# Ordering of the FFN-stage steps across engines, the router's PSUM placement and the output-store semaphore in a three-stage software-pipelined mLSTM cross-attention + MoE-LoRA kernel

A Trainium2 kernel in raw Bass, reviewed for correctness before it was run.

## The reference

~~~python
import numpy as np
import jax
import jax.numpy as jnp
def _softmax(x, axis=-1):
    return jax.nn.softmax(x, axis=axis)
def _gelu(x):
    return jax.nn.gelu(x, approximate=True)
def _silu(x):
    return jax.nn.silu(x)
def _sigmoid(x):
    return jax.nn.sigmoid(x)
def _layernorm(x, axis=-1, eps=1e-05):
    m = jnp.mean(x, axis=axis, keepdims=True)
    v = jnp.var(x, axis=axis, keepdims=True)
    return (x - m) / jnp.sqrt(v + eps)
def _scatter_add(tgt, idx, src, axis=0):
    return tgt.at[idx].add(src)
def _segment_sum(src, seg, n):
    return jax.ops.segment_sum(src, seg, n)
kernel_name = 'mk_xattn_ffn_d1_seqx_r2_679473'
def setup_inputs(seed: int=0):
    np.random.seed(seed)
    _w = jnp.asarray
    def _rec_inputs():
        import jax
        import jax.numpy as jnp
        _rk = jax.random.key(seed)
        x = -0.0003929 + 0.9999 * jax.random.normal(jax.random.fold_in(_rk, 1), (32, 512, 512), jnp.float32)
        _lenS = 512 - jax.random.randint(jax.random.fold_in(_rk, 7), (32,), 0, max(1, 512 // 4) + 1, jnp.int32)
        _lenS2 = 512 - jax.random.randint(jax.random.fold_in(_rk, 8), (32,), 0, max(1, 512 // 4) + 1, jnp.int32)
        _ctx_1024P = jax.random.normal(jax.random.fold_in(_rk, 11), (32, 16, 512), jnp.float32)
        _ctx_1024c = jax.random.dirichlet(jax.random.fold_in(_rk, 511), 0.3 * jnp.ones((16,), jnp.float32), (32, 512))
        _ctx_1024t = jnp.einsum('bsk,bkd->bsd', _ctx_1024c, _ctx_1024P)
        _ctx_1024t = _ctx_1024t * jax.lax.rsqrt(jnp.mean(jnp.square(_ctx_1024t)) + 1e-12) * 0.953939
        ctx_1024 = 2.81802e-05 + 1.00001 * (_ctx_1024t + 0.3 * jax.random.normal(jax.random.fold_in(_rk, 611), (32, 512, 512), jnp.float32))
        itok_SxS2_0_2016 = jax.random.randint(jax.random.fold_in(_rk, 12), (512, 512), 0, 2017, jnp.int32)
        return (x, ctx_1024, itok_SxS2_0_2016)
    x, ctx_1024, itok_SxS2_0_2016 = _rec_inputs()
    def _L0_xattn_setup():
        import jax, jax.numpy as jnp
        import numpy as np
        B, S, DIM, NH = (128, 64, 512, 8)
        DH = DIM // NH
        EPS = 1e-06
        LN_EPS = 1e-05
        def _make_hops(n):
            hops = np.zeros((n, n), dtype=np.int64)
            cur = 1
            for i in range(n):
                for j in range(i + 1, n):
                    hops[i, j] = cur
                    hops[j, i] = cur
                    cur += 1
            return (hops, cur)
        def _mlstm_forward(q, k, v, igate_w, igate_b, fgate_w, fgate_b, rpe, ln_w, ln_b, hops):
            Bq, Sq, _ = q.shape
            pos_emb = rpe[hops]
            gate_in = jnp.concatenate([q, k, v], axis=-1)
            ig = gate_in @ igate_w.T + igate_b
            fg = gate_in @ fgate_w.T + fgate_b
            ig = jnp.transpose(ig, (0, 2, 1))
            fg = jnp.transpose(fg, (0, 2, 1))
            qh = q.reshape(Bq, Sq, NH, DH).transpose(0, 2, 1, 3)
            kh = k.reshape(Bq, Sq, NH, DH).transpose(0, 2, 1, 3)
            vh = v.reshape(Bq, Sq, NH, DH).transpose(0, 2, 1, 3)
            log_f = jax.nn.log_sigmoid(fg)
            csum = jnp.cumsum(log_f, axis=-1)
            csum = jnp.concatenate([jnp.zeros((Bq, NH, 1), csum.dtype), csum], axis=-1)
            lfm = csum[:, :, :, None] - csum[:, :, None, :]
            ltr = jnp.tril(jnp.ones((Sq, Sq), dtype=bool))
            log_fg_matrix = jnp.where(ltr, lfm[:, :, 1:, 1:], -jnp.inf)
            log_D = log_fg_matrix + ig[:, :, None, :]
            max_log_D = jnp.max(log_D, axis=-1, keepdims=True)
            D = jnp.exp(log_D - max_log_D)
            k_scaled = kh / np.sqrt(DH).astype(np.float32)
            pe = pos_emb.reshape(Sq, Sq, NH, DH)
            k_hop = jnp.einsum('bhvc,vmhc->bhvm', qh, pe)
            qk = jnp.einsum('bhsd,bhtd->bhst', qh, k_scaled)
            C = (qk + k_hop) * D
            normalizer = jnp.maximum(jnp.abs(jnp.sum(C, axis=-1, keepdims=True)), jnp.exp(-max_log_D))
            Cn = C / (normalizer + EPS)
            h = Cn @ vh
            mu = jnp.mean(h, axis=-1, keepdims=True)
            var = jnp.mean(jnp.square(h - mu), axis=-1, keepdims=True)
            hn = (h - mu) / jnp.sqrt(var + LN_EPS)
            w = (1.0 + ln_w).reshape(NH, DH)
            b = ln_b.reshape(NH, DH)
            hn = hn * w[None, :, None, :] + b[None, :, None, :]
            return hn.transpose(0, 2, 1, 3).reshape(Bq, Sq, DIM)
        key = jax.random.key(seed)
        ks = jax.random.split(key, 8)
        hops_np, curnum = _make_hops(S)
        return {'q': jax.random.normal(ks[0], (B, S, DIM), dtype=jnp.float32), 'k': jax.random.normal(ks[1], (B, S, DIM), dtype=jnp.float32), 'v': jax.random.normal(ks[2], (B, S, DIM), dtype=jnp.float32), 'igate_w': jax.random.normal(ks[3], (NH, 3 * DIM), dtype=jnp.float32) * 0.02, 'igate_b': jax.random.normal(ks[4], (NH,), dtype=jnp.float32) * 0.1, 'fgate_w': jax.random.normal(ks[5], (NH, 3 * DIM), dtype=jnp.float32) * 0.02, 'fgate_b': jnp.linspace(3.0, 6.0, NH, dtype=jnp.float32), 'rpe': jax.random.normal(ks[6], (curnum, DIM), dtype=jnp.float32) * 0.02, 'ln_w': jax.random.normal(ks[7], (DIM,), dtype=jnp.float32) * 0.1, 'ln_b': jnp.zeros((DIM,), dtype=jnp.float32), 'hops': jnp.asarray(hops_np)}
    _L0_xattn_all = _L0_xattn_setup()
    _L0_xattn_in = {k: v for k, v in _L0_xattn_all.items() if k in ('igate_w', 'igate_b', 'fgate_w', 'fgate_b', 'rpe', 'ln_w', 'ln_b')}
    del _L0_xattn_all
    def _L0_ffn_setup():
        import jax, jax.numpy as jnp
        import numpy as np
        D_MODEL = 512
        D_OUT = 512
        RANK = 16
        NUM_TRUE = 8
        NUM_NULL = 2
        TOP_K = 2
        SCALING = 32.0 / 16.0
        key = jax.random.key(seed)
        ks = jax.random.split(key, 6)
        x = jax.random.normal(ks[0], (4, 2048, D_MODEL), dtype=jnp.float32)
        base_w = jax.random.normal(ks[1], (D_OUT, D_MODEL), dtype=jnp.float32) / np.sqrt(D_MODEL)
        base_b = jax.random.normal(ks[2], (D_OUT,), dtype=jnp.float32) * 0.01
        gate_w = jax.random.normal(ks[3], (NUM_TRUE + NUM_NULL, D_MODEL), dtype=jnp.float32) / np.sqrt(D_MODEL)
        lora_A = jax.random.normal(ks[4], (NUM_TRUE, RANK, D_MODEL), dtype=jnp.float32) / np.sqrt(D_MODEL)
        lora_B = jax.random.normal(ks[5], (NUM_TRUE, D_OUT, RANK), dtype=jnp.float32) * 0.01
        return {'x': x, 'base_w': base_w, 'base_b': base_b, 'gate_w': gate_w, 'lora_A': lora_A, 'lora_B': lora_B}
    _L0_ffn_all = _L0_ffn_setup()
    _L0_ffn_in = {k: v for k, v in _L0_ffn_all.items() if k in ('base_w', 'base_b', 'gate_w', 'lora_A', 'lora_B')}
    del _L0_ffn_all
    return {'x': x, 'ctx_1024': ctx_1024, 'itok_SxS2_0_2016': itok_SxS2_0_2016, 'L0_xattn_igate_w': _L0_xattn_in['igate_w'], 'L0_xattn_igate_b': _L0_xattn_in['igate_b'], 'L0_xattn_fgate_w': _L0_xattn_in['fgate_w'], 'L0_xattn_fgate_b': _L0_xattn_in['fgate_b'], 'L0_xattn_rpe': _L0_xattn_in['rpe'], 'L0_xattn_ln_w': _L0_xattn_in['ln_w'], 'L0_xattn_ln_b': _L0_xattn_in['ln_b'], 'L0_ffn_base_w': _L0_ffn_in['base_w'], 'L0_ffn_base_b': _L0_ffn_in['base_b'], 'L0_ffn_gate_w': _L0_ffn_in['gate_w'], 'L0_ffn_lora_A': _L0_ffn_in['lora_A'], 'L0_ffn_lora_B': _L0_ffn_in['lora_B']}
def reference(x, ctx_1024, itok_SxS2_0_2016, L0_xattn_igate_w, L0_xattn_igate_b, L0_xattn_fgate_w, L0_xattn_fgate_b, L0_xattn_rpe, L0_xattn_ln_w, L0_xattn_ln_b, L0_ffn_base_w, L0_ffn_base_b, L0_ffn_gate_w, L0_ffn_lora_A, L0_ffn_lora_B):
    import jax
    import jax.numpy as jnp
    def _L0_xattn_ref(q, k, v, igate_w, igate_b, fgate_w, fgate_b, rpe, ln_w, ln_b, hops):
        import jax, jax.numpy as jnp
        import numpy as np
        B, S, DIM, NH = (128, 64, 512, 8)
        DH = DIM // NH
        EPS = 1e-06
        LN_EPS = 1e-05
        def _make_hops(n):
            hops = np.zeros((n, n), dtype=np.int64)
            cur = 1
            for i in range(n):
                for j in range(i + 1, n):
                    hops[i, j] = cur
                    hops[j, i] = cur
                    cur += 1
            return (hops, cur)
        def _mlstm_forward(q, k, v, igate_w, igate_b, fgate_w, fgate_b, rpe, ln_w, ln_b, hops):
            Bq, Sq, _ = q.shape
            pos_emb = rpe[hops]
            gate_in = jnp.concatenate([q, k, v], axis=-1)
            ig = gate_in @ igate_w.T + igate_b
            fg = gate_in @ fgate_w.T + fgate_b
            ig = jnp.transpose(ig, (0, 2, 1))
            fg = jnp.transpose(fg, (0, 2, 1))
            qh = q.reshape(Bq, Sq, NH, DH).transpose(0, 2, 1, 3)
            kh = k.reshape(Bq, Sq, NH, DH).transpose(0, 2, 1, 3)
            vh = v.reshape(Bq, Sq, NH, DH).transpose(0, 2, 1, 3)
            log_f = jax.nn.log_sigmoid(fg)
            csum = jnp.cumsum(log_f, axis=-1)
            csum = jnp.concatenate([jnp.zeros((Bq, NH, 1), csum.dtype), csum], axis=-1)
            lfm = csum[:, :, :, None] - csum[:, :, None, :]
            ltr = jnp.tril(jnp.ones((Sq, Sq), dtype=bool))
            log_fg_matrix = jnp.where(ltr, lfm[:, :, 1:, 1:], -jnp.inf)
            log_D = log_fg_matrix + ig[:, :, None, :]
            max_log_D = jnp.max(log_D, axis=-1, keepdims=True)
            D = jnp.exp(log_D - max_log_D)
            k_scaled = kh / np.sqrt(DH).astype(np.float32)
            pe = pos_emb.reshape(Sq, Sq, NH, DH)
            k_hop = jnp.einsum('bhvc,vmhc->bhvm', qh, pe)
            qk = jnp.einsum('bhsd,bhtd->bhst', qh, k_scaled)
            C = (qk + k_hop) * D
            normalizer = jnp.maximum(jnp.abs(jnp.sum(C, axis=-1, keepdims=True)), jnp.exp(-max_log_D))
            Cn = C / (normalizer + EPS)
            h = Cn @ vh
            mu = jnp.mean(h, axis=-1, keepdims=True)
            var = jnp.mean(jnp.square(h - mu), axis=-1, keepdims=True)
            hn = (h - mu) / jnp.sqrt(var + LN_EPS)
            w = (1.0 + ln_w).reshape(NH, DH)
            b = ln_b.reshape(NH, DH)
            hn = hn * w[None, :, None, :] + b[None, :, None, :]
            return hn.transpose(0, 2, 1, 3).reshape(Bq, Sq, DIM)
        return _mlstm_forward(q, k, v, igate_w, igate_b, fgate_w, fgate_b, rpe, ln_w, ln_b, hops)
    def _L0_ffn_ref(x, base_w, base_b, gate_w, lora_A, lora_B):
        import jax, jax.numpy as jnp
        import numpy as np
        D_MODEL = 512
        D_OUT = 512
        RANK = 16
        NUM_TRUE = 8
        NUM_NULL = 2
        TOP_K = 2
        SCALING = 32.0 / 16.0
        xf = x.reshape(-1, x.shape[-1])
        logits = jnp.einsum('td,ed->te', xf, gate_w)
        probs = jax.nn.softmax(logits, axis=-1)
        weights, selected = jax.lax.top_k(probs, TOP_K)
        true_mask = (selected < NUM_TRUE).astype(weights.dtype)
        tw = weights * true_mask
        denom = tw.sum(axis=-1, keepdims=True)
        denom = jnp.where(denom > 0, denom, jnp.ones_like(denom))
        nw = tw / denom
        onehot = jax.nn.one_hot(selected, NUM_TRUE, dtype=nw.dtype)
        ew = jnp.einsum('tk,tke->te', nw, onehot)
        z = jnp.einsum('td,erd->ter', xf, lora_A)
        moe = jnp.einsum('ter,te,eor->to', z, ew, lora_B) * SCALING
        base = jnp.einsum('td,od->to', xf, base_w) + base_b
        out = (base + moe).reshape(x.shape[:-1] + (D_OUT,))
        return out
    x = x + _L0_xattn_ref(_layernorm(x, axis=-1), ctx_1024, ctx_1024, L0_xattn_igate_w, L0_xattn_igate_b, L0_xattn_fgate_w, L0_xattn_fgate_b, L0_xattn_rpe, L0_xattn_ln_w, L0_xattn_ln_b, itok_SxS2_0_2016)
    x = x + _L0_ffn_ref(_layernorm(x, axis=-1), L0_ffn_base_w, L0_ffn_base_b, L0_ffn_gate_w, L0_ffn_lora_A, L0_ffn_lora_B)
    return x
_drawn_inputs = setup_inputs
def setup_inputs(seed=0):
    import zlib
    import numpy as np
    out = dict(_drawn_inputs(seed))
    spreads = {'L0_xattn_ln_b': (0.0, 0.1)}
    factors = {'L0_xattn_igate_b': 64.0, 'L0_ffn_base_b': 8.0}
    for name, (base, spread) in spreads.items():
        noise = np.random.default_rng([zlib.crc32(name.encode()), seed]).standard_normal(out[name].shape)
        drawn = base * np.exp(spread * noise) if base else spread * noise
        out[name] = jnp.asarray(drawn.astype(out[name].dtype))
    for name, factor in factors.items():
        out[name] = (out[name] * factor).astype(out[name].dtype)
    return out
~~~

## The kernel before

This version deadlocked:

~~~text
DeadlockException: Deadlock detected!
simulate(): machine quiescent with 10 timeline(s) still parked — deadlock:
  core 0 I-11398: parked on SemWait { wait: SyncWait { sync_type: semaphore, id: 167, ant_name: Some("dve_a"), wait_mode: sem_ge_reg, wait_value: None, wait_reg: Some("SP_tmp_751") }, receive_overhead_ns: 0 }
  core 0 I-11667: parked on DeviceAcquire { device: Engine { engine: PE, component: WAIT_STAGE }, role: OTHER, parts: DeviceParts { mask: 65535, mode: 0 } }
  core 0 I-2261: parked on SemWait { wait: SyncWait { sync_type: semaphore, id: 175, ant_name: Some("dve_f"), wait_mode: sem_ge_reg, wait_value: None, wait_reg: Some("Pool_tmp_2258") }, receive_overhead_ns: 35 }
  core 0 I-2263: parked on DeviceAcquire { device: Engine { engine: Pool, component: WAIT_STAGE }, role: OTHER, parts: DeviceParts { mask: 65535, mode: 0 } }
  core 0 I-3707: parked on SemWait { wait: SyncWait { sync_type: semaphore, id: 178, ant_name: Some("pool_f"), wait_mode: sem_ge_reg, wait_value: None, wait_reg: Some("Activation_tmp_3704") }, receive_overhead_ns: 4 }
  core 0 I-6009: parked on SemWait { wait: SyncWait { sync_type: semaphore, id: 176, ant_name: Some("act_f"), wait_mode: sem_ge_reg, wait_value: None, wait_reg: Some("DVE_tmp_6005") }, receive_overhead_ns: 11 }
  core 0 I-9839: parked on DeviceAcquire { device: Engine { engine: PE, component: WAIT_STAGE }, role: OTHER, parts: DeviceParts { mask: 65535, mode: 0 } }
[cut]
~~~

Parts that the change does not touch are left out, as marked.

~~~python
from contextlib import ExitStack
import concourse.bass as bass
from concourse import mybir
P = 128
F32 = mybir.dt.float32
I32 = mybir.dt.int32
U32 = mybir.dt.uint32
ALU = mybir.AluOpType
ACT = mybir.ActivationFunctionType
AX_X = mybir.AxisListType.X
BANK = 512
LN_EPS = 1e-5
NORM_EPS = 1e-6
ROUTE_SCALING = 2.0
class Stage:
    BEFORE = 2
    def __init__(self, sem, steps):
        self.sem, self.steps = sem, list(steps)
        self.number = {s: n + 1 for n, s in enumerate(self.steps)}
        self.n = len(self.steps)
        self.at = 0
    def start(self, engine):
# ... lines 23 to 32 left out
def build(nc, x, ctxt, hops, igate_w, igate_b, fgate_w, fgate_b, rpe, ln_w, ln_b,
          base_w, base_b, gate_w, lora_A, lora_B, out):
    B, S, DIM = x.shape
    NH = igate_w.shape[0]
    DH = DIM // NH
    KT = DIM // P
    ST = S // P
    E_ALL = gate_w.shape[0]
    E, RANK = lora_A.shape[0], lora_A.shape[1]
    ER = E * RANK
    HPT = P // DH
    assert HPT == 2 and ER == P and B * HPT * 2 == P and ST == 4 and KT == 4
    VG = P // B
    SEG_GROUPS = P // VG
    GROUPS = S // VG
    FG = 32
    GR = FG + NH
    Q_OFF = {3: 0, 0: 512, 2: 640, 1: 1024}
    K_OFF = {0: 0, 1: 512, 3: 896, 2: 1024}
    K_BANKS = [[0], [1, 3], [2]]
    CAUSAL = P * ST * (ST + 1) // 2
    with ExitStack() as ctx:
        def sem(name):
            return ctx.enter_context(nc.semaphore(name))
        psum = ctx.enter_context(nc.psum_tensor("psum", [P, 8 * BANK], F32))
        ARENA = 51900
        arena = ctx.enter_context(nc.sbuf_tensor("arena", [P, ARENA], F32))
        top = [0]
        def place(n):
            top[0] += n
            assert top[0] <= ARENA, top[0]
            return arena[:, top[0] - n:top[0]]
        def bank(n, width=BANK):
            return psum[:, n * BANK:n * BANK + width]
        ident = place(P)
# ... lines 68 to 121 left out
        ffn_xT = place(DIM).rearrange("p (k s) -> p k s", k=KT)
        mixT = place(P)
        mix = place(P)
        out_tile = [place(DIM) for _ in range(2)]
        g_z, g_m, g_l, g_c, g_a = [place(S) for _ in range(5)]
        g_rows = place(S)
        statT = [place(ST * GR).rearrange("p (t g) -> p t g", t=ST) for _ in range(2)]
        row_sum = place(ST * NH).rearrange("p (t h) -> p t h", t=ST)
        rden = place(ST * NH).rearrange("p (t h) -> p t h", t=ST)
        head_mu = place(NH)
        head_rs = place(NH)
        f_stats = place(16)
        logits = place(E_ALL)
        probs = place(E_ALL)
        route = place(64)
        print("arena", top[0])
        hop_dram = [nc.dram_tensor(f"hop_products_{s}", (NH * B, P, P * (s + 1)), F32).ap() for s in range(ST)]
        a_dram = nc.dram_tensor("gate_rows", (B, NH, S), F32).ap()
        weights_loaded = sem("weights_loaded")
        gate_rows_zero = sem("gate_rows_zero")
        mgates_loaded = sem("mgates_loaded")
        pool_setup = sem("pool_setup")
        dve_setup = sem("dve_setup")
        pe_setup = sem("pe_setup")
        passed = {e: sem(f"waits_passed_{e}") for e in ("dve", "pool")}
        setup_evac = sem("setup_evac")
        x_group_loaded = [sem(f"x_group_loaded{i}") for i in range(2)]
        hop_stored = [sem(f"hop_stored{i}") for i in range(2)]
        dve_q = Stage(sem("dve_q"), ["stats", "mean", "norm"])
        pe_q = Stage(sem("pe_q"), ["turn"])
        act_q = Stage(sem("act_q"), ["ln", "rstd", "lo", "hi"])
# ... lines 153 to 211 left out
        act_a = Stage(sem("act_a"), act_a_steps)
        pool_a = Stage(sem("pool_a"), [("mask", h) for h in heads])
        LAYER = [0, 1, 3, 5]
        NORM = [1, 2, 4, 6]
        ROUTE = [2, 3, 5, 7]
        BASE = [3, 4, 6, 8]
        xr_loaded = [sem(f"xr_loaded{i}") for i in range(2)]
        out_stored = [sem(f"out_stored{i}") for i in range(2)]
        dve_f_steps, act_f_steps, pe_f_steps, pool_f_steps = [], [], [], []
        for h in range(NH + 1):
            for t in tiles:
                if ROUTE[t] == h:
                    dve_f_steps.append(("norm", t))
            for t in tiles:
                if LAYER[t] == h:
                    dve_f_steps += [(n, t) for n in ("sum", "mu", "sq_sum")]
                    act_f_steps.append(("square", t))
                    pool_f_steps += [(n, t) for n in ("x_b", "center", "scale", "weight")]
            for t in tiles:
                if NORM[t] == h:
                    dve_f_steps += [(n, t) for n in ("x1", "stats", "mean")]
                    pool_f_steps.append(("x1_b", t))
            b_now = [t for t in tiles if BASE[t] == h]
            r_now = [t for t in tiles if ROUTE[t] == h]
            for t in b_now:
                dve_f_steps.append(("out", t))
                act_f_steps.append(("mixT", t))
                pe_f_steps += [("mix", t), ("base", t)]
            for t in tiles:
                if LAYER[t] == h:
                    act_f_steps += [("head_ln", t), ("head_rs", t)]
            for t in r_now:
                dve_f_steps += [(n, t) for n in ("max", "shift", "rsum", "prob", "top", "where", "which", "first",
                                                 "both", "pick", "guard", "rpick", "weight", "mix")]
                act_f_steps.append(("xT", t))
                pe_f_steps += [("turn", t), ("route", t)]
            for t in tiles:
                if NORM[t] == h:
# ... lines 250 to 282 left out
        K_SCALE = float(DH) ** -0.5
        jobs.append(([mgate_sum[0:GR, k * P:(k + 1) * P] for k in range(KT)], GR, GR, gate_cT, 1.0 / K_SCALE, True))
        N_WEIGHTS = 16 * 10
# ... lines 286 to 325 left out
        def hop_copy(engine, copy, stages, s, g, k, par, o, part):
# ... lines 327 to 330 left out
            if o[0] == "turn":
                n = v * nmt + o[2]
                engine.wait_ge(pe_h[s].sem, pe_h[s].done(g, ("prod", (v - 2) % VG), 1 if v < 2 else 0))
                copy(rowsT[v % 2][:, :, o[2] * P:(o[2] + 1) * P],
                     bank(1 + n % 2).rearrange("p (k m) -> p k m", k=KT)).then_inc(stage.sem, stage.step(o))
            else:
                if v == 0:
                    engine.wait_ge(hop_stored[par], k * 32 + (SEG_GROUPS // 2 * s + 1) * 32)
                i = 1 - part
                width = P * nmt
                lo = (i * VG + v) * width
                copy(hop_out[par][:, lo:lo + width], bank(3 + 2 * (v % 2) + i, width)).then_inc(
                    stage.sem, stage.step(o))
        @block.sync
        def _(sp):
            for i in range(2):
                sp.sem_inc(hop_stored[i], 32)
            sp.dma_start(hops_raw.bitcast(I32).rearrange("p (t m) -> p t m", t=ST),
                         hops.rearrange("(t p) m -> p t m", p=P)).then_inc(weights_loaded, 16)
            sp.dma_start(base_raw, base_o).then_inc(weights_loaded, 16)
            sp.dma_start(lora_a_raw, lora_A.rearrange("e r d -> (e r) d")).then_inc(weights_loaded, 16)
            sp.dma_start(gate_raw[0:E_ALL, :], gate_w[:, :]).then_inc(weights_loaded, 16)
            for t in range(KT):
                sp.dma_start(lora_b_raw[:, t, :, :],
                             lora_B.rearrange("e (t o) r -> t o e r", t=KT)[t]).then_inc(weights_loaded, 16)
            sp.dma_start(ln_w1, ln_w.partition_broadcast(P)).then_inc(weights_loaded, 16)
            sp.dma_start(ln_b_all, ln_b.partition_broadcast(P)).then_inc(weights_loaded, 16)
            sp.wait_ge(gate_rows_zero, 1)
            n = 0
            for dst, src in ((mgate_raw[0:NH, :], igate_w[:, :]), (mgate_raw[FG:GR, :], fgate_w[:, :]),
                             (ig_b[0:NH, :], igate_b.rearrange("(h o) -> h o", o=1)),
                             (fg_b[FG:GR, :], fgate_b.rearrange("(h o) -> h o", o=1)),
                             (base_b_all, base_b.partition_broadcast(P))):
                sp.dma_start(dst, src).then_inc(mgates_loaded, 16)
            def load_group(par, g):
                for v in range(VG):
                    sp.dma_start(x_group[par][v * B:(v + 1) * B, :], x_groups[g, v, :, :]).then_inc(
                        x_group_loaded[par], 16)
            load_group(0, 0)
            load_group(1, 1)
            sp.wait_ge(setup_evac, len(jobs))
            def hop_body(s, k, last):
                width = VG * P * (s + 1)
                for par in range(2):
# ... lines 375 to 389 left out
            def load_hop(r, h):
                sp.wait_ge(dve_a.sem, dve_a.done(r.b, ("add", (h - 2) % NH), 1 if h < 2 else 0))
                for i in range(ST):
                    sp.dma_start(hop_in[h % 2][:, Q_OFF[i]:Q_OFF[i] + P * (i + 1)],
                                 hop_load[i][h, r.b, :, :]).then_inc(hop_loaded[h % 2], 16)
            def load_a(r, h):
                sp.wait_ge(act_a.sem, act_a.done(r.b, ("exp", h), 1))
                if h == 0:
                    sp.wait_ge(a_stored, r.b * 16 + 16)
                sp.dma_start(a_all[:, h, :], a_dram[r.b, h, :].partition_broadcast(P)).then_inc(a_loaded[h], 16)
            def run(rp, ra, rf):
# ... lines 401 to 403 left out
                for h in range(NH + 1):
# ... lines 405 to 410 left out
                    if rp and h == 6:
                        sp.wait_ge(dve_p.sem, dve_p.done(rp.b, "a"))
                        sp.dma_start(a_dram[rp.b, :, :], g_a[0:NH, :]).then_inc(a_stored, 16)
                    if rp and h == 7:
                        for i in range(NH - 1):
# ... lines 416 to 422 left out
                    for t in tiles:
                        if rf and BASE[t] == h:
                            sp.wait_ge(dve_f.sem, dve_f.done(rf.b, ("out", t)))
                            sp.dma_start(out_tiles[rf.b, t, :, :], out_tile[t % 2]).then_inc(out_stored[t % 2], 16)
            batch_loop(sp, run)
            for i in range(2):
                sp.wait_ge(out_stored[i], 16 * (2 * B) + 32)
        @block.gpsimd
        def _(pool):
# ... lines 432 to 470 left out
            def run(rp, ra, rf):
                for h in range(NH + 1):
# ... lines 473 to 481 left out
                    for t in tiles:
                        if rf and LAYER[t] == h:
                            pool.wait_ge(xr_loaded[t % 2], rf.b * 32 + 16 * (t // 2 + 1))
                            nc.gpsimd.tensor_tensor(x_res[t % 2], x_res[t % 2], ln_b_all, ALU.add).then_inc(
                                pool_f.sem, pool_f.step(("x_b", t)))
                            pool.wait_ge(dve_f.sem, dve_f.done(rf.b, ("mu", t)))
                            pool.wait_ge(dve_f.sem, dve_f.done(rf.b, ("x1", (t - 1) % ST), 1 if t < 1 else 0))
                            nc.gpsimd.tensor_tensor(att_c, att[rf.par][:, t, :, :],
                                                    head_mu.unsqueeze(2).to_broadcast([P, NH, DH]), ALU.add).then_inc(
                                pool_f.sem, pool_f.step(("center", t)))
                            pool.wait_ge(act_f.sem, act_f.done(rf.b, ("head_rs", t)))
                            nc.gpsimd.tensor_tensor(att_c, att_c, head_rs.unsqueeze(2).to_broadcast([P, NH, DH]),
                                                    ALU.mult).then_inc(pool_f.sem, pool_f.step(("scale", t)))
                            pool.wait_ge(pool_f.sem, pool_f.done(rf.b, ("scale", t)))
                            flat = att_c.rearrange("p h d -> p (h d)")
                            nc.gpsimd.tensor_tensor(flat, flat, ln_w1, ALU.mult).then_inc(
                                pool_f.sem, pool_f.step(("weight", t)))
                    for t in tiles:
                        if rf and NORM[t] == h:
                            pool.wait_ge(dve_f.sem, dve_f.done(rf.b, ("x1", t)))
                            pool.wait_ge(dve_f.sem, dve_f.done(rf.b, ("out", (t - 2) % ST), 1 if t < 2 else 0))
                            nc.gpsimd.tensor_tensor(x1_b[t % 2], x1[t % 2], base_b_all, ALU.add).then_inc(
                                pool_f.sem, pool_f.step(("x1_b", t)))
                    for k, at in enumerate((5, 6, 7, 8)):
# ... lines 506 to 516 left out
        def _(act):
            def rstd(stage, rnd, ln, power, dst, variance, scale=1.0):
                nc.scalar.activation(dst, variance, ACT.Ln, bias=eps_col, scale=scale).then_inc(
                    stage.sem, stage.step(ln))
                act.wait_ge(stage.sem, stage.done(rnd, ln))
                nc.scalar.activation(dst, dst, ACT.Exp, scale=-0.5).then_inc(stage.sem, stage.step(power))
            nc.scalar.preload_act_table_set("natural_log_exp_and_others")
            act_q.start(act)
# ... lines 525 to 559 left out
            def run(rp, ra, rf):
# ... lines 561 to 580 left out
                def floors():
                    act.wait_ge(dve_p.sem, dve_p.done(rp.b, "maxlog"))
                    nc.scalar.activation(g_rows[FG:GR, :], g_c[0:NH, :], ACT.Exp, scale=-1.0).then_inc(
                        act_p.sem, act_p.step("floor"))
                for h in range(NH + 1):
# ... lines 586 to 595 left out
                    if rp and h == 7:
# ... lines 597 to 599 left out
                        act.wait_ge(dve_a.sem, dve_a.done(rp.b, ("den", NH // 2 - 1), 2))
                        nc.scalar.copy(statT[rp.par], bank(6).rearrange("p (t s) -> p t s", t=ST)[:, :, 0:GR]).then_inc(act_p.sem, act_p.step("stats"))
                    for t in tiles:
                        if rf and LAYER[t] == h:
                            act.wait_ge(pool_f.sem, pool_f.done(rf.b, ("center", t)))
                            act.wait_ge(dve_f.sem, dve_f.done(rf.b, ("sq_sum", (t - 1) % ST), 1 if t < 1 else 0))
                            nc.scalar.square(att_sq, att_c).then_inc(act_f.sem, act_f.step(("square", t)))
                    for t in tiles:
                        if rf and BASE[t] == h:
                            act.wait_ge(pe_f.sem, pe_f.done(rf.b, ("mix", t)))
                            act.wait_ge(pe_f.sem, pe_f.done(rf.b, ("base", (t - 1) % ST), 1 if t < 1 else 0))
                            nc.scalar.copy(mixT, bank(7, P)).then_inc(act_f.sem, act_f.step(("mixT", t)))
                    if ra and h:
                        g = h - 1
                        for n, group in enumerate(K_BANKS):
# ... lines 615 to 620 left out
                            nc.scalar.copy(scoresT[g % 3][:, lo:lo + width],
                                           bank(3 + (3 * g + n) % 2, width)).then_inc(
                                act_a.sem, act_a.step(("turn", g, n)))
                    for t in tiles:
                        if rf and LAYER[t] == h:
                            act.wait_ge(dve_f.sem, dve_f.done(rf.b, ("sq_sum", t)))
                            rstd(act_f, rf.b, ("head_ln", t), ("head_rs", t), head_rs, head_rs, 1.0 / DH)
                    for t in tiles:
                        if rf and ROUTE[t] == h:
                            act.wait_ge(pe_f.sem, pe_f.done(rf.b, ("turn", t)))
                            act.wait_ge(pe_f.sem, pe_f.done(rf.b, ("base", (t - 1) % ST), 1 if t < 1 else 0))
                            nc.scalar.copy(ffn_xT.rearrange("p k s -> p (k s)"), bank(7)).then_inc(
                                act_f.sem, act_f.step(("xT", t)))
                    if rp and 1 <= h <= ST:
# ... lines 635 to 641 left out
                    if ra:
                        p = {3: 0, 5: 1, 7: 2, 8: 3}.get(h)
                        if p is not None:
                            act.wait_ge(pe_a.sem, pe_a.done(ra.b, ("pv", p)))
                            nc.scalar.copy(attT, bank(5)).then_inc(act_a.sem, act_a.step(("att", p)))
                    for t in tiles:
                        if rf and NORM[t] == h:
# ... lines 649 to 663 left out
        def _(dve):
# ... lines 665 to 679 left out
            nc.vector.tensor_tensor(mgate_sum[0:GR, :], mgate_raw[0:GR, DIM:2 * DIM], mgate_raw[0:GR, 2 * DIM:3 * DIM],
                                    ALU.add).then_inc(dve_setup, 1)
            nc.vector.tensor_scalar(ln_w1, ln_w1, 1.0, None, ALU.add).then_inc(dve_setup, 1)
            nc.vector.tensor_copy(experts, experts.bitcast(I32)).then_inc(dve_setup, 1)
            for n, (srcs, rows_in, cols, dst, scale, split) in enumerate(jobs):
                dve.wait_ge(pe_setup, n + 1)
                src = bank(n % 8, len(srcs) * cols)
                if split:
                    src = src.rearrange("p (k c) -> p k c", k=len(srcs))
                nc.vector.tensor_scalar(dst, src, scale, None, ALU.mult).then_inc(setup_evac, 1)
            dve.wait_ge(setup_evac, len(jobs))
            def query_stats(par, g, half):
# ... lines 692 to 719 left out
            def run(rp, ra, rf):
                def stats_query(t):
                    st = xq_stats[t % 2]
                    dve.wait_ge(xq_loaded[t % 2], rp.b * 32 + 16 * (t // 2 + 1))
# ... lines 724 to 733 left out
                def gates_1():
                    dve.wait_ge(pe_p.sem, pe_p.done(rp.b, "gates"))
                    G = bank(6)
                    nc.vector.tensor_scalar(g_z[0:NH, :], G[FG:GR, :], fg_b[FG:GR, :], None, ALU.add).then_inc(
                        dve_p.sem, dve_p.step("z"))
                    dve.wait_ge(dve_p.sem, dve_p.done(rp.b, "z"))
                    nc.vector.scalar_tensor_tensor(g_l[0:NH, :], g_z[0:NH, :], -1.0, g_z[0:NH, :], ALU.mult,
                                                   ALU.max).then_inc(
                        dve_p.sem, dve_p.step("abs"))
                    nc.vector.tensor_scalar(g_m[0:NH, :], g_z[0:NH, :], 0.0, None, ALU.min).then_inc(
                        dve_p.sem, dve_p.step("min"))
                def gates_2():
                    G = bank(6)
                    dve.wait_ge(act_p.sem, act_p.done(rp.b, "ln"))
                    dve.wait_ge(dve_p.sem, dve_p.done(rp.b, "min"))
                    nc.vector.tensor_tensor(g_m[0:NH, :], g_m[0:NH, :], g_l[0:NH, :], ALU.subtract).then_inc(
                        dve_p.sem, dve_p.step("logf"))
                    dve.wait_ge(dve_p.sem, dve_p.done(rp.b, "logf"))
                    dve.wait_ge(act_p.sem, act_p.done(rp.b, "floor", 1))
                    nc.vector.tensor_tensor_scan(g_c[0:NH, :], one[0:NH, :].to_broadcast([NH, S]), g_m[0:NH, :], 0.0, ALU.mult,
                                                 ALU.add).then_inc(dve_p.sem, dve_p.step("cum"))
                    dve.wait_ge(dve_p.sem, dve_p.done(rp.b, "cum"))
                    dve.wait_ge(a_stored, rp.b * 16)  if not isinstance(rp.b, int) or rp.b else None
                    nc.vector.scalar_tensor_tensor(g_a[0:NH, :], G[0:NH, :], ig_b[0:NH, :], g_c[0:NH, :], ALU.add,
                                                   ALU.subtract).then_inc(dve_p.sem, dve_p.step("a"))
                    dve.wait_ge(dve_p.sem, dve_p.done(rp.b, "a"))
                    nc.vector.tensor_tensor_scan(g_z[0:NH, :], g_a[0:NH, :], g_a[0:NH, :], -3.0e38, ALU.max,
                                                 ALU.max).then_inc(dve_p.sem, dve_p.step("cmax"))
                    dve.wait_ge(dve_p.sem, dve_p.done(rp.b, "cmax"))
                    dve.wait_ge(pe_p.sem, pe_p.done(rp.b, "stats", 1))
                    nc.vector.tensor_scalar(g_rows[0:NH, :], g_z[0:NH, :], -1.0, None, ALU.mult).then_inc(
                        dve_p.sem, dve_p.step("neg"))
                    nc.vector.tensor_tensor(g_c[0:NH, :], g_c[0:NH, :], g_z[0:NH, :], ALU.add).then_inc(
                        dve_p.sem, dve_p.step("maxlog"))
                def head_out(p):
                    dve.wait_ge(pe_a.sem, pe_a.done(ra.b, ("back", p)))
                    dve.wait_ge(dve_a.sem, dve_a.done(ra.b, ("rden", p)))
                    dve.wait_ge(pool_f.sem, pool_f.done(ra.b, ("center", ST - 1), 2))
                    dve.wait_ge(dve_f.sem, dve_f.done(ra.b, ("sum", ST - 1), 2))
                    src = bank(5).rearrange("p (t h d) -> p t h d", t=ST, h=2)
                    nc.vector.tensor_tensor(att[ra.par][:, :, 2 * p:2 * p + 2, :], src,
                                            rden[:, :, 2 * p:2 * p + 2].unsqueeze(3).to_broadcast([P, ST, 2, DH]),
                                            ALU.mult).then_inc(dve_a.sem, dve_a.step(("att", p)))
                for h in range(NH + 1):
                    if ra and h < NH:
# ... lines 779 to 781 left out
                        dve.wait_ge(pe_a.sem, pe_a.done(ra.b, ("turn", (h - 2) % NH, 2), 1 if h < 2 else 0))
                        nc.vector.tensor_tensor(scores[b], psum[:, 0:CAUSAL], hop_in[b], ALU.add).then_inc(
                            dve_a.sem, dve_a.step(("add", h)))
                    if rp and 1 <= h <= ST:
# ... lines 786 to 788 left out
                    for t in tiles:
                        if rf and ROUTE[t] == h:
                            dve.wait_ge(act_f.sem, act_f.done(rf.b, ("rstd", t)))
                            dve.wait_ge(pe_f.sem, pe_f.done(rf.b, ("turn", (t - 1) % ST), 1 if t < 1 else 0))
                            nc.vector.tensor_scalar(ffn_x, x1[t % 2], f_stats[:, 6:7], f_stats[:, 7:8], ALU.subtract,
                                                    ALU.mult).then_inc(dve_f.sem, dve_f.step(("norm", t)))
                    for t in tiles:
                        if rf and LAYER[t] == h:
                            dve.wait_ge(pool_f.sem, pool_f.done(rf.b, ("center", (t - 1) % ST), 1 if t < 1 else 0))
                            dve.wait_ge(dve_a.sem, dve_a.done(rf.b, ("att", 3)))
                            nc.vector.tensor_reduce(head_mu, att[rf.par][:, t, :, :], AX_X, ALU.add).then_inc(
                                dve_f.sem, dve_f.step(("sum", t)))
                            dve.wait_ge(dve_f.sem, dve_f.done(rf.b, ("sum", t)))
                            nc.vector.tensor_scalar(head_mu, head_mu, -1.0 / DH, None, ALU.mult).then_inc(
                                dve_f.sem, dve_f.step(("mu", t)))
                    if ra and h < NH:
                        dve.wait_ge(pool_a.sem, pool_a.done(ra.b, ("mask", h)))
                        dve.wait_ge(dve_a.sem, dve_a.done(ra.b, ("add", h)))
                        for i in range(ST):
                            part = slice(Q_OFF[i], Q_OFF[i] + P * (i + 1))
# ... lines 809 to 812 left out
                        if h % 2:
# ... lines 814 to 816 left out
                            dve.wait_ge(act_p.sem, act_p.done(ra.b, "stats"))
                            nc.vector.scalar_tensor_tensor(rden[:, :, two], row_sum[:, :, two], -1.0,
                                                           statT[ra.par][:, :, FG + 2 * p:FG + 2 * p + 2],
                                                           ALU.mult, ALU.max).then_inc(
                                dve_a.sem, dve_a.step(("den", p)))
                            dve.wait_ge(dve_a.sem, dve_a.done(ra.b, ("den", p)))
                            nc.vector.tensor_tensor(rden[:, :, two], rden[:, :, two], row_sum[:, :, two],
                                                    ALU.max).then_inc(dve_a.sem, dve_a.step(("abs", p)))
                            dve.wait_ge(dve_a.sem, dve_a.done(ra.b, ("abs", p)))
                            nc.vector.tensor_scalar(rden[:, :, two], rden[:, :, two], NORM_EPS, None,
                                                    ALU.add).then_inc(dve_a.sem, dve_a.step(("eps", p)))
                            dve.wait_ge(dve_a.sem, dve_a.done(ra.b, ("eps", p)))
                            nc.vector.reciprocal(rden[:, :, two], rden[:, :, two]).then_inc(
                                dve_a.sem, dve_a.step(("rden", p)))
                    for t in tiles:
                        if rf and LAYER[t] == h:
                            dve.wait_ge(act_f.sem, act_f.done(rf.b, ("square", t)))
                            dve.wait_ge(pool_f.sem, pool_f.done(rf.b, ("scale", (t - 1) % ST), 1 if t < 1 else 0))
                            nc.vector.tensor_reduce(head_rs, att_sq, AX_X, ALU.add).then_inc(
                                dve_f.sem, dve_f.step(("sq_sum", t)))
                    for t in tiles:
                        if rf and NORM[t] == h:
                            i = t % 2
                            dve.wait_ge(pool_f.sem, pool_f.done(rf.b, ("weight", t)))
                            dve.wait_ge(pool_f.sem, pool_f.done(rf.b, ("x1_b", (t - 2) % ST), 1 if t < 2 else 0))
                            nc.vector.tensor_tensor(x1[i], att_c.rearrange("p h d -> p (h d)"), x_res[i],
                                                    ALU.add).then_inc(dve_f.sem, dve_f.step(("x1", t)))
                            dve.wait_ge(dve_f.sem, dve_f.done(rf.b, ("x1", t)))
                            nc.vector.bn_stats(f_stats[:, 0:6], x1[i]).then_inc(dve_f.sem, dve_f.step(("stats", t)))
                            dve.wait_ge(dve_f.sem, dve_f.done(rf.b, ("stats", t)))
                            stand_alone(dve, "dve")
                            nc.vector.bn_aggr(f_stats[:, 6:8], f_stats[:, 0:6]).then_inc(
                                dve_f.sem, dve_f.step(("mean", t)))
                    for t in tiles:
                        if rf and BASE[t] == h:
                            i = t % 2
                            dve.wait_ge(pe_f.sem, pe_f.done(rf.b, ("base", t)))
                            dve.wait_ge(pool_f.sem, pool_f.done(rf.b, ("x1_b", t)))
                            dve.wait_ge(out_stored[i], rf.b * 32 + 16 * (t // 2) + 32)
                            nc.vector.tensor_tensor(out_tile[i], bank(7), x1_b[i], ALU.add).then_inc(
                                dve_f.sem, dve_f.step(("out", t)))
                    for t in tiles:
                        if rf and ROUTE[t] == h:
                            router(rf, t)
                    if rp and h < ST:
                        stats_query(h)
                    if ra:
                        for p in {4: [0], 6: [1], 8: [2, 3]}.get(h, []):
                            head_out(p)
                    if rp and h == 5:
                        gates_1()
            def router(rf, t):
                Z = bank(2)[:, 2 * P:2 * P + ER + E_ALL]
                mx, se, rse, den, dz, rd = (route[:, c:c + 1] for c in range(6))
                top8, where8, which = route[:, 8:16], route[:, 16:24].bitcast(U32), route[:, 24:26]
                picked, mask, weight = route[:, 28:28 + E_ALL], route[:, 40:40 + E_ALL], route[:, 52:52 + E]
                def then(name):
                    dve.wait_ge(dve_f.sem, dve_f.done(rf.b, (name, t)))
                dve.wait_ge(pe_f.sem, pe_f.done(rf.b, ("route", t)))
                nc.vector.tensor_reduce(mx, Z[:, ER:ER + E_ALL], AX_X, ALU.max).then_inc(
                    dve_f.sem, dve_f.step(("max", t)))
                then("max")
                nc.vector.tensor_scalar(logits, Z[:, ER:ER + E_ALL], mx, None, ALU.subtract).then_inc(
                    dve_f.sem, dve_f.step(("shift", t)))
                dve.wait_ge(act_f.sem, act_f.done(rf.b, ("exp", t)))
                nc.vector.reciprocal(rse, se).then_inc(dve_f.sem, dve_f.step(("rsum", t)))
                then("rsum")
                nc.vector.tensor_scalar(probs, probs, rse, None, ALU.mult).then_inc(dve_f.sem, dve_f.step(("prob", t)))
                then("prob")
                stand_alone(dve, "dve")
                nc.vector.max(top8, probs).then_inc(dve_f.sem, dve_f.step(("top", t)))
                then("top")
                stand_alone(dve, "dve")
# ... lines 890 to 892 left out
                then("which")
                nc.vector.tensor_scalar(mask, experts, which[:, 0:1], None, ALU.is_equal).then_inc(
                    dve_f.sem, dve_f.step(("first", t)))
                then("first")
                nc.vector.scalar_tensor_tensor(picked, experts, which[:, 1:2], mask, ALU.is_equal, ALU.add).then_inc(
                    dve_f.sem, dve_f.step(("both", t)))
                then("both")
                nc.vector.tensor_tensor_reduce(weight, probs[:, 0:E], picked[:, 0:E], 1.0, 0.0, ALU.mult, ALU.add,
                                               den).then_inc(dve_f.sem, dve_f.step(("pick", t)))
                then("pick")
                nc.vector.scalar_tensor_tensor(dz, den, 0.0, den, ALU.is_le, ALU.add).then_inc(
                    dve_f.sem, dve_f.step(("guard", t)))
                then("guard")
                nc.vector.reciprocal(rd, dz).then_inc(dve_f.sem, dve_f.step(("rpick", t)))
                then("rpick")
                nc.vector.tensor_scalar(weight, weight, rd, None, ALU.mult).then_inc(
                    dve_f.sem, dve_f.step(("weight", t)))
                then("weight")
# ... lines 911 to 918 left out
        def _(pe):
# ... lines 920 to 941 left out
            def hop_body(s, k, last_body):
                nmt = s + 1
                def copied(g, steps):
                    for part, stages in ((0, dve_h), (1, act_h)):
                        own = [o for o in steps if evacuated_by(nmt, (o[0], o[1] % VG, *o[2:]), part)]
                        if own:
                            o = own[-1]
                            pe.wait_ge(stages[s].sem, stages[s].done(g, (o[0], o[1] % VG, *o[2:]), int(o[1] < 0)))
                for par in range(2):
                    g = k * 2 + par
# ... lines 952 to 979 left out
            def run(rp, ra, rf):
# ... lines 981 to 1027 left out
                for h in range(NH + 1):
                    if ra and h < NH:
                        pe.wait_ge(dve_a.sem, dve_a.done(ra.b, ("add", (h - 1) % NH), 1 if h < 1 else 0))
                        pe.wait_ge(pool_p.sem, pool_p.done(ra.b, ("pad", h // 2)))
                        if h == 0:
# ... lines 1033 to 1042 left out
                    for t in tiles:
                        if rf and BASE[t] == h:
                            pe.wait_ge(dve_f.sem, dve_f.done(rf.b, ("mix", t)))
                            nc.tensor.transpose(bank(7)[:, 0:P], mix, ident).then_inc(pe_f.sem, pe_f.step(("mix", t)))
                            pe.wait_ge(act_f.sem, act_f.done(rf.b, ("mixT", t)))
                            for k in range(KT):
                                nc.tensor.matmul(bank(7), ffn_xT[:, k, :], base_wT[:, k, :], start=(k == 0), stop=False)
                            nc.tensor.matmul(bank(7), mixT, lora_bT, start=False, stop=True).then_inc(
                                pe_f.sem, pe_f.step(("base", t)))
                    if ra and h:
# ... lines 1053 to 1081 left out
                        prepare("c", 3)
                        gates()
                    if ra:
                        if h in (3, 5, 7):
                            values((h - 3) // 2)
                        if h in (4, 6):
                            values_back((h - 4) // 2)
                    if ra and h == NH:
                        values(3)
                        values_back(3)
                    for t in tiles:
                        if rf and ROUTE[t] == h:
                            pe.wait_ge(act_f.sem, act_f.done(rf.b, ("xT", t)))
                            pe.wait_ge(dve_f.sem, dve_f.done(rf.b, ("mix", (t - 1) % ST), 1 if t < 1 else 0))
                            for k in range(KT):
                                last = nc.tensor.matmul(bank(2)[:, 2 * P:2 * P + ER + E_ALL], ffn_xT[:, k, :],
                                                        route_wT[:, k, :], start=(k == 0), stop=(k == KT - 1))
                            last.then_inc(pe_f.sem, pe_f.step(("route", t)))
            batch_loop(pe, run)
_INS = ['x', 'ctx_1024', 'itok_SxS2_0_2016', 'L0_xattn_igate_w', 'L0_xattn_igate_b', 'L0_xattn_fgate_w',
        'L0_xattn_fgate_b', 'L0_xattn_rpe', 'L0_xattn_ln_w', 'L0_xattn_ln_b', 'L0_ffn_base_w', 'L0_ffn_base_b',
        'L0_ffn_gate_w', 'L0_ffn_lora_A', 'L0_ffn_lora_B']
_OUTS = [((32, 512, 512), 'float32')]
def kernel(**inputs):
    import numpy as _np
    import concourse.bacc as _bacc
    from concourse import mybir as _mybir
    from concourse.bass_utils import run_bass_kernel_spmd as _run
    nc = _bacc.Bacc("TRN2", target_bir_lowering=False, num_devices=1)
    arrays, args = {}, []
    for name in _INS:
        a = _np.ascontiguousarray(inputs[name])
        arrays[f"in_{name}_dram"] = a
        args.append(nc.dram_tensor(f"in_{name}_dram", a.shape, _mybir.dt.from_np(a.dtype), kind="ExternalInput").ap())
    for i, (shape, dtype) in enumerate(_OUTS):
        dt = _mybir.dt.from_np(_np.dtype(dtype))
        args.append(nc.dram_tensor(f"out_{i}_dram", shape, dt, kind="ExternalOutput").ap())
# ... lines 1119 to 1122 left out
~~~

## The change

The kernel pipelines three batches through prepare, attention and FFN stages, with raw semaphores numbered by `Stage` step lists. The change reorders the vector engine's FFN work: the previous tile's `x1`/`stats`/`mean` come ahead of the current tile's `sq_sum`, and `stats_query` comes ahead of the router. The router's logits and LoRA products move from the spare columns of bank 2, beside the attention scores, to bank 7, which the FFN chain already uses. The output-store semaphores are seeded with 32 so that the first store of each slot has a credit, and some leftover lines are tidied.

~~~diff
--- before.py
+++ after.py
@@ -133,9 +133,8 @@
         f_stats = place(16)
         logits = place(E_ALL)
         probs = place(E_ALL)
         route = place(64)
-        print("arena", top[0])
         hop_dram = [nc.dram_tensor(f"hop_products_{s}", (NH * B, P, P * (s + 1)), F32).ap() for s in range(ST)]
         a_dram = nc.dram_tensor("gate_rows", (B, NH, S), F32).ap()
         weights_loaded = sem("weights_loaded")
         gate_rows_zero = sem("gate_rows_zero")
@@ -223,15 +222,16 @@
                 if ROUTE[t] == h:
                     dve_f_steps.append(("norm", t))
             for t in tiles:
                 if LAYER[t] == h:
-                    dve_f_steps += [(n, t) for n in ("sum", "mu", "sq_sum")]
+                    dve_f_steps += [(n, t) for n in ("sum", "mu")]
                     act_f_steps.append(("square", t))
                     pool_f_steps += [(n, t) for n in ("x_b", "center", "scale", "weight")]
             for t in tiles:
                 if NORM[t] == h:
                     dve_f_steps += [(n, t) for n in ("x1", "stats", "mean")]
                     pool_f_steps.append(("x1_b", t))
+            dve_f_steps += [("sq_sum", t) for t in tiles if LAYER[t] == h]
             b_now = [t for t in tiles if BASE[t] == h]
             r_now = [t for t in tiles if ROUTE[t] == h]
             for t in b_now:
                 dve_f_steps.append(("out", t))
@@ -344,8 +344,9 @@
         @block.sync
         def _(sp):
             for i in range(2):
                 sp.sem_inc(hop_stored[i], 32)
+                sp.sem_inc(out_stored[i], 32)
             sp.dma_start(hops_raw.bitcast(I32).rearrange("p (t m) -> p t m", t=ST),
                          hops.rearrange("(t p) m -> p t m", p=P)).then_inc(weights_loaded, 16)
             sp.dma_start(base_raw, base_o).then_inc(weights_loaded, 16)
             sp.dma_start(lora_a_raw, lora_A.rearrange("e r d -> (e r) d")).then_inc(weights_loaded, 16)
@@ -355,9 +356,8 @@
                              lora_B.rearrange("e (t o) r -> t o e r", t=KT)[t]).then_inc(weights_loaded, 16)
             sp.dma_start(ln_w1, ln_w.partition_broadcast(P)).then_inc(weights_loaded, 16)
             sp.dma_start(ln_b_all, ln_b.partition_broadcast(P)).then_inc(weights_loaded, 16)
             sp.wait_ge(gate_rows_zero, 1)
-            n = 0
             for dst, src in ((mgate_raw[0:NH, :], igate_w[:, :]), (mgate_raw[FG:GR, :], fgate_w[:, :]),
                              (ig_b[0:NH, :], igate_b.rearrange("(h o) -> h o", o=1)),
                              (fg_b[FG:GR, :], fgate_b.rearrange("(h o) -> h o", o=1)),
                              (base_b_all, base_b.partition_broadcast(P))):
@@ -752,9 +752,10 @@
                     dve.wait_ge(act_p.sem, act_p.done(rp.b, "floor", 1))
                     nc.vector.tensor_tensor_scan(g_c[0:NH, :], one[0:NH, :].to_broadcast([NH, S]), g_m[0:NH, :], 0.0, ALU.mult,
                                                  ALU.add).then_inc(dve_p.sem, dve_p.step("cum"))
                     dve.wait_ge(dve_p.sem, dve_p.done(rp.b, "cum"))
-                    dve.wait_ge(a_stored, rp.b * 16)  if not isinstance(rp.b, int) or rp.b else None
+                    if not isinstance(rp.b, int) or rp.b:
+                        dve.wait_ge(a_stored, rp.b * 16)
                     nc.vector.scalar_tensor_tensor(g_a[0:NH, :], G[0:NH, :], ig_b[0:NH, :], g_c[0:NH, :], ALU.add,
                                                    ALU.subtract).then_inc(dve_p.sem, dve_p.step("a"))
                     dve.wait_ge(dve_p.sem, dve_p.done(rp.b, "a"))
                     nc.vector.tensor_tensor_scan(g_z[0:NH, :], g_a[0:NH, :], g_a[0:NH, :], -3.0e38, ALU.max,
@@ -828,14 +829,8 @@
                             dve.wait_ge(dve_a.sem, dve_a.done(ra.b, ("eps", p)))
                             nc.vector.reciprocal(rden[:, :, two], rden[:, :, two]).then_inc(
                                 dve_a.sem, dve_a.step(("rden", p)))
                     for t in tiles:
-                        if rf and LAYER[t] == h:
-                            dve.wait_ge(act_f.sem, act_f.done(rf.b, ("square", t)))
-                            dve.wait_ge(pool_f.sem, pool_f.done(rf.b, ("scale", (t - 1) % ST), 1 if t < 1 else 0))
-                            nc.vector.tensor_reduce(head_rs, att_sq, AX_X, ALU.add).then_inc(
-                                dve_f.sem, dve_f.step(("sq_sum", t)))
-                    for t in tiles:
                         if rf and NORM[t] == h:
                             i = t % 2
                             dve.wait_ge(pool_f.sem, pool_f.done(rf.b, ("weight", t)))
                             dve.wait_ge(pool_f.sem, pool_f.done(rf.b, ("x1_b", (t - 2) % ST), 1 if t < 2 else 0))
@@ -847,27 +842,33 @@
                             stand_alone(dve, "dve")
                             nc.vector.bn_aggr(f_stats[:, 6:8], f_stats[:, 0:6]).then_inc(
                                 dve_f.sem, dve_f.step(("mean", t)))
                     for t in tiles:
+                        if rf and LAYER[t] == h:
+                            dve.wait_ge(act_f.sem, act_f.done(rf.b, ("square", t)))
+                            dve.wait_ge(pool_f.sem, pool_f.done(rf.b, ("scale", (t - 1) % ST), 1 if t < 1 else 0))
+                            nc.vector.tensor_reduce(head_rs, att_sq, AX_X, ALU.add).then_inc(
+                                dve_f.sem, dve_f.step(("sq_sum", t)))
+                    for t in tiles:
                         if rf and BASE[t] == h:
                             i = t % 2
                             dve.wait_ge(pe_f.sem, pe_f.done(rf.b, ("base", t)))
                             dve.wait_ge(pool_f.sem, pool_f.done(rf.b, ("x1_b", t)))
                             dve.wait_ge(out_stored[i], rf.b * 32 + 16 * (t // 2) + 32)
                             nc.vector.tensor_tensor(out_tile[i], bank(7), x1_b[i], ALU.add).then_inc(
                                 dve_f.sem, dve_f.step(("out", t)))
+                    if rp and h < ST:
+                        stats_query(h)
                     for t in tiles:
                         if rf and ROUTE[t] == h:
                             router(rf, t)
-                    if rp and h < ST:
-                        stats_query(h)
                     if ra:
                         for p in {4: [0], 6: [1], 8: [2, 3]}.get(h, []):
                             head_out(p)
                     if rp and h == 5:
                         gates_1()
             def router(rf, t):
-                Z = bank(2)[:, 2 * P:2 * P + ER + E_ALL]
+                Z = bank(7)[:, 0:ER + E_ALL]
                 mx, se, rse, den, dz, rd = (route[:, c:c + 1] for c in range(6))
                 top8, where8, which = route[:, 8:16], route[:, 16:24].bitcast(U32), route[:, 24:26]
                 picked, mask, weight = route[:, 28:28 + E_ALL], route[:, 40:40 + E_ALL], route[:, 52:52 + E]
                 def then(name):
@@ -1093,9 +1094,9 @@
                         if rf and ROUTE[t] == h:
                             pe.wait_ge(act_f.sem, act_f.done(rf.b, ("xT", t)))
                             pe.wait_ge(dve_f.sem, dve_f.done(rf.b, ("mix", (t - 1) % ST), 1 if t < 1 else 0))
                             for k in range(KT):
-                                last = nc.tensor.matmul(bank(2)[:, 2 * P:2 * P + ER + E_ALL], ffn_xT[:, k, :],
+                                last = nc.tensor.matmul(bank(7)[:, 0:ER + E_ALL], ffn_xT[:, k, :],
                                                         route_wT[:, k, :], start=(k == 0), stop=(k == KT - 1))
                             last.then_inc(pe_f.sem, pe_f.step(("route", t)))
             batch_loop(pe, run)
 _INS = ['x', 'ctx_1024', 'itok_SxS2_0_2016', 'L0_xattn_igate_w', 'L0_xattn_igate_b', 'L0_xattn_fgate_w',
~~~

## The check

The check is the build for the chip, then a run in the instruction-level simulator with its race detector on. The run must end, and the outputs must be finite and agree with the reference within bounds. The ways it can end:

A. it passes
B. a data race: two accesses to the same memory (SBUF, PSUM or DRAM) that nothing orders, a PSUM bank conflict among them
C. a semaphore race: a wait that different increments can meet, or an increment or clear that is not ordered with a wait and can change what the wait sees
D. deadlock or hang: instructions wait on each other for ever, whether the build finds the cycle, the simulator stops, or the run times out
E. NaN or inf turns up in an output or on the way
F. wrong values: finite, but they differ from the reference by more than the check allows
G. a read of memory that was never written or still holds another tile's data, or an access out of bounds
H. the build refuses the kernel: no space, an operand or instruction that the hardware rules do not allow, or a check of the builder such as low-precision accumulation
I. the chip stops the program with an error

## The review, before the run

**The cycle in the old report.** `LAYER` is [0,1,3,5] and `NORM` is [1,2,4,6], so the two lists meet only at h = 1 (tile 1 in LAYER, tile 0 in NORM). In the old order:
- DVE waited there for `("square", 1)`.
- ACT's square waits for Pool `("center", 1)`.
- Pool's center waits for DVE `("x1", 0)`, which stood after `sq_sum` on DVE.

That matches the parked waits on act_f, pool_f and dve_f. In the new order `x1 0` needs `weight 0`, which Pool issues at h = 0. Pool's center 1, ACT's square 1 and DVE's sq_sum 1 then follow, so the cycle is gone.

**Step numbers against issue order.** The DVE list per h is now norm; sum, mu; x1, stats, mean; sq_sum; out; router. The DVE code issues in the same order. `stats_query` uses dve_p, so moving it past the router leaves both numberings intact.

**Other h, walked for cycles.**
- h = 3: `center 2` needs `x1 1` from h = 2. `out 0` needs base 0, mixT 0 and then mix 0 from h = 2.
- h = 4 and 6: `x1_b 2` needs `out 0`, and `x1_b 3` needs `out 1`. Both were issued earlier.
- h = 5: `center 3` needs `x1 2` from h = 4.
- h = 2, 3, 5, 7: the router waits for PE `route` and ACT `exp`. With `stats_query` first, an ACT stream that does the query rstd before `exp` can no longer block it, and the other ACT order also works.

**out_stored.** Each slot takes two stores per batch. DVE waits for `rf.b * 32 + 16 * (t // 2) + 32`. With the seed `sp.sem_inc(out_stored[i], 32)` this is exactly "all earlier stores of this slot landed". The closing wait `16 * (2 * B) + 32` equals the final count. Two stores of one slot are never in flight together, because the next `out` waits for the previous store. No mixed increments can meet a wait early.

**Bank 7.** Its users form a serial chain:
- PE `turn t` is read by ACT `xT t`.
- PE `route t` waits for `xT t`, and DVE reads `Z`.
- PE `mix t` waits for DVE `("mix", t)`, and ACT reads for `mixT t`.
- PE `base t` waits for `mixT t`, and DVE reads for `out t`.

`ROUTE` = [2,3,5,7] and `BASE` = [3,4,6,8] put no other FFN write between route t and mix t. The old place was columns 256–393 of bank 2, beside the live scores `psum[:, 0:CAUSAL]` with CAUSAL = 1280. By the Trainium skill's PSUM page, a `first_mm` matmul clears the written-bits of the whole bank on the quadrants it writes, and engines collide per bank and quadrant. The move removes both dangers. The 138 columns fit, and PE and DVE use the same slice.

**SBUF reuse, checked safe.**
- `head_rs`: `sq_sum t` waits for Pool `scale t-1`.
- `att_sq`: square t waits for `sq_sum t-1`.
- `att_c`: center t waits for `x1 t-1`; scale t waits for `head_rs t`, which follows square t.
- `f_stats`: at h = 2 norm 0 precedes stats 1 on DVE, and the self-wait on `("x1", 1)` covers it.
- `x1`, `x1_b`: guarded by the `(t - 2) % ST` waits.
- `ffn_xT`, `mixT`: guarded by `base (t-1)`.
- `mix`: `out t-1` precedes router t on DVE, and it implies that PE has read the old `mix`.

**Numerics.** Top-2 over 10 experts, masking to 8, the zero-denominator guard and renormalising match the reference. Head layer norm uses -mean, sum/DH and eps 1e-5. Both agree in fp32.

**Least trusted place.** The PE `turn` block is not shown. At h = 3, `norm 1` is numbered before `out 0`, so `turn 1` must wait for `out 0` explicitly or it overwrites bank 7 under DVE's read. The unshown tail of ACT also matters at h = 5, where `exp 2` must precede the gate softplus because DVE runs `gates_1` after the router. The reported cycle stopped the FFN stage at h = 1, so that report gives no evidence about its later steps. The neighbouring visible waits are consistently careful.

A 0.66, B 0.10, C 0.03, D 0.11, E 0.01, F 0.05, G 0.02, H 0.01, I 0.01

Forecast: A

## The result

The version passed the check.

## Why

**The reported cycle.** `LAYER = [0, 1, 3, 5]` and `NORM = [1, 2, 4, 6]` share only h = 1, with tile 1 in the first list and tile 0 in the second. In the old code order:
- DVE's `sq_sum` loop, which waits for `("square", t)`, stands ahead of its `x1` loop.
- ACT waits for `("center", t)` and then issues `square`. This is its only printed wait on `pool_f`.
- Pool waits for `("x1", (t - 1) % ST)` and then issues `center`.

So at h = 1 DVE waits for ACT's square 1, ACT waits for Pool's center 1, and Pool waits for x1 0, which DVE has not reached. The report parks DVE on `act_f`, ACT on `pool_f` and Pool on `dve_f`, which fits. In the new order x1 0 comes first. It needs weight 0, which belongs to h = 0, so the chain runs on. Pool's wait itself must stay: `att_c` is a single buffer, and without the wait center 1 could overwrite it under x1 0's read (not run).

**Numbers follow the code.** The list moved together with the code. Counted from 1 within a round, the new list gives sum 0, mu 0, sq_sum 0 as 1 to 3, then sum 1, mu 1, x1 0, stats 0, mean 0, sq_sum 1 as 4 to 9. DVE issues them in that order.

Had only the code moved, x1 0 would keep the number 7 while being the sixth increment. DVE's own `dve.wait_ge(dve_f.sem, dve_f.done(rf.b, ("x1", t)))` would then wait for a seventh that only the next instruction gives. The number 6 in ACT's wait for sq_sum 1 would then belong to x1 0's increment. This is not run, and the body of `step` is left out, so it might refuse such a mismatch.

**Store credits.** Each slot takes two stores per batch. Ahead of the `out` of batch b, tile t, its slot has had 2b + t//2 stores. The seed plus those stores gives 32 + 16·(2b + t//2), exactly the wait `rf.b * 32 + 16 * (t // 2) + 32`. The last wait, with B = 32, is 16·64 + 32 = 1056, again the full count.

No printed line of the old version seeds this semaphore. Without a seed the first `out` waits for 32 at a count of 0, while the sync engine stores only after `out`: a second deadlock, behind the first. A seed of 48 would let `out` overwrite a tile still being stored. Neither is run on its own.

**Bank 7.** `route` waits for `("xT", t)`, so ACT has read the transpose. PE's mix transpose waits for `("mix", t)`, the last router step. `base` waits for `("mixT", t)`, and `out` waits for `("base", t)`. The step list puts `turn` after `base`, and `ROUTE` and `BASE` share only h = 3, where turn 1 and out 0 fall close together. What holds turn 1 until out 0 has read the bank stands in lines left out; the clean race detector supports that the order is there.

In the old place, columns 256 to 393 of bank 2, the scores end at column 255 of the same bank. The printed PE waits before the next scores are for `("add", (h - 1) % NH)` and for Pool's `("pad", h // 2)`, not for the router's reads. The Trainium skill's page "PSUM — Partial Sum Buffer" says that accesses by two engines to one bank and quadrant collide even at disjoint columns.

**Not settled.** The old run stopped before it could try the later steps, and no run takes the edits one at a time. It stays open which of them, beyond the reorder, the pass needed; for moving `stats_query` nothing printed shows a need.

## On a chip

The simulator's pass does not show that the inverse square roots built from `ACT.Ln` and `ACT.Exp` keep their accuracy on silicon. The Trainium skill's page "ScalarE: Activation LUTs" gives for exp a measured error of up to 165 ULP on [1, 2) and a computed one of up to 187 ULP over [-10, 10], and advises measuring. The Trainium skill's DMA page also asks that a DMA's semaphore be 0 at its first DMA use, while `out_stored` is seeded with 32 before its first store; the simulator's pass does not show that a chip accepts this. No chip run is shown.

## The review in hindsight

The forecast was right. Three steps decided it: intersecting `LAYER` with `NORM` and following h = 1 through DVE, ACT and Pool; checking that the `dve_f` step list moved with the code; and counting `out_stored` to exact equality at each wait and at the end.

It also named the right weak spot, turn 1 against out 0 in bank 7, which it could not close from the printed lines.

Two flaws are real. It says that the move to bank 7 "removes both dangers", but the cleared written-bits were not shown to be one. The four `route` matmuls are issued back to back on one engine, and the page it cites says that clearing bits leaves the data alone. Only the bank conflict is a danger that the printed code supports.

It also counted the seed as exact without saying that the old printed code had none. Unless a line left out seeds it, the first `out` wait alone would have hung there, so the old version carried a second likely deadlock that its report could not show.

## What to carry to other kernels

When waits are numbered from a step list, compare the list with the issue order on the engine after every reorder, since the two must move together. For a deadlock across engines, find the trips where two tiles' steps meet and follow the waits there in code order. A deadlock report shows only the first stop, so count the first wait and the last wait of every credit semaphore behind it as well. Before placing a result in the spare columns of a PSUM bank, check which other engine uses that bank at that time.
